# A change to a kernel

A Trainium2 kernel in Tile for eight cores. Each change is traced through the code before it is run; then its result is given, and at the end why.

## The inputs

From the reference program:

~~~python
kernel_name = 'mk_recurrent_d1_jaxref_r8_fd75f4'
~~~

The reference program's inputs, by name, type and shape, before any split over the cores:

~~~text
L0_attn_hidden: bfloat16 [2, 1024, 128]
L0_attn_norm1_w: bfloat16 [128]
L0_attn_norm2_w: bfloat16 [128]
L0_attn_g_wq: bfloat16 [128, 128]
L0_attn_g_kv_down: bfloat16 [128, 32]
L0_attn_g_k_up: bfloat16 [32, 32]
L0_attn_g_v_up: bfloat16 [32, 32]
L0_attn_g_wo: bfloat16 [128, 128]
L0_attn_l_wq: bfloat16 [128, 128]
L0_attn_l_wk: bfloat16 [128, 32]
L0_attn_l_wv: bfloat16 [128, 32]
L0_attn_l_wo: bfloat16 [128, 128]
L0_ffn_router_weight: bfloat16 [8, 128]
L0_ffn_router_bias: bfloat16 [8]
L0_ffn_gate_up_proj: bfloat16 [8, 512, 128]
L0_ffn_gate_up_proj_bias: bfloat16 [8, 512]
L0_ffn_down_proj: bfloat16 [8, 128, 256]
L0_ffn_down_proj_bias: bfloat16 [8, 128]
~~~

## The kernel

This version passes the check below.

~~~python
import numpy as np
import ml_dtypes
import concourse.bass as bass
from concourse import mybir
F32 = mybir.dt.float32
I32 = mybir.dt.int32
BF = mybir.dt.bfloat16
AF = mybir.ActivationFunctionType
ALU = mybir.AluOpType
AX = mybir.AxisListType
CORES = ("core_a", "core_b", "hbm")
G4 = ("core_b", "hbm")
GROUPS = [list(range(8))]
def input_shard_spec():
    return {
        "L0_attn_hidden": ("core_a", None, None),
        "L0_attn_g_wq": (None, G4),
        "L0_attn_g_k_up": (None, G4),
        "L0_attn_g_v_up": (None, G4),
        "L0_ffn_gate_up_proj": (CORES, None, None),
        "L0_ffn_gate_up_proj_bias": (CORES, None),
        "L0_ffn_down_proj": (CORES, None, None),
    }
def _rope_table(pos, base):
    inv = 1.0 / base ** (np.arange(0, 8, 2, dtype=np.float32) / np.float32(8))
    ang = pos[:, None].astype(np.float32) * inv[None, :].astype(np.float32)
    c, s = np.cos(ang), np.sin(ang)
    C = np.repeat(c, 2, axis=1)
    S = np.stack([-s, s], axis=-1).reshape(len(pos), 8)
    return np.stack([C, S], axis=1).astype(np.float32)
def _tables():
    g = _rope_table(np.arange(1024), 1000000.0).reshape(8, 128, 2, 8).transpose(1, 0, 2, 3)
    l = _rope_table(np.arange(288), 10000.0).reshape(3, 96, 2, 8).transpose(1, 0, 2, 3)
    cons = np.zeros((128, 176), np.float32)
    cons[:, :128] = g.reshape(128, 128)
    cons[:96, 128:] = l.reshape(96, 48)
    per = np.zeros((8, 128, 336), ml_dtypes.bfloat16)
    flags = np.zeros((8, 128, 8), np.float32)
    for c in range(8):
        b, j = divmod(c, 4)
        flags[c, :, 4 * b:4 * b + 4] = 1.0
        for kt, (q0, w) in enumerate(QW):
            kk = 96 * kt + np.arange(96)[:, None]
            qq = q0 + np.arange(w)[None, :]
            d = qq - kk
            m = (d >= 0) & (d < 32)
            if j == 0:
                m &= kk >= 32
            per[c, :96, QOFF[kt]:QOFF[kt] + w] = m
    per[:, :, 320:336] = flags.view(ml_dtypes.bfloat16)
    return cons, per
QW = ((32, 96), (96, 128), (192, 96))
QOFF = (0, 96, 224)
SCALE = float(1 / np.sqrt(8))
PMAX = float(7.0 * (1.0 + np.tanh(0.851 * 7.0)))
LATE = 5
def kernel(tc, ins, outs):
    nc = tc.nc
    cons_np, per_np = _tables()
    dr = dict(cons=nc.inline_tensor(cons_np, name="ropec"), per=nc.inline_tensor(per_np, name="percore"))
    with tc.sbuf_pool(name="sb", bufs=1) as sb, tc.sbuf_pool(name="wk", bufs=2) as wk, \
            tc.psum_pool(name="ps", bufs=1) as ps:
        aw = sb.tile([128, 8, 768], BF, name="aw")
        got = sb.tile([32, 8, 288], BF, name="got")
        ao = sb.tile([128, 2, 8, 128], BF, name="ao")
        with tc.manual_schedule():
            with tc.collective(replica_groups=GROUPS, shared_outs=[aw[:], got[:], ao[:, 0], ao[:, 1]], sems=4) as cc:
                _body(tc, nc, ins, outs[0], dr, sb, wk, ps, cc, aw, got, ao)
def _body(tc, nc, ins, out, dr, sb, wk, ps, cc, aw, got, ao):
    V, A, T, P = nc.vector, nc.scalar, nc.tensor, nc.gpsimd
    x = ins["L0_attn_hidden"][0]
    r_w, r_a, r_o0, r_o1 = cc.sems
    def S_(dt=F32, n=1024):
        return ps.tile([128, n], dt, name="s", tag="s", bufs=2)
    def F_(dt=F32, n=512):
        return ps.tile([128, n], dt, name="f", tag="f", bufs=3)
    def tl(shape, dt, name):
        return sb.tile(shape, dt, name=name)
    def fill(eng, ap, val):
        two = np.array([val, val], ml_dtypes.bfloat16).view(np.float32)[0]
        eng.memset(ap.bitcast(F32), float(two))
    xa = tl([128, 8, 128], BF, "xa")
    xr = x.rearrange("(t p) d -> p t d", p=128)
    n1 = tl([128, 1], BF, "n1")
    wg = tl([128, 64], BF, "wg")
    kvu = tl([32, 16], BF, "kvu")
    cons = tl([128, 176], F32, "cons")
    nc.sync.dma_start(out=xa[:, 0:4], in_=xr[:, 0:4])
    nc.scalar.dma_start(out=n1[:], in_=ins["L0_attn_norm1_w"][:].unsqueeze(1))
    nc.sync.dma_start(out=wg[:, 32:64], in_=ins["L0_attn_g_kv_down"][:, :])
    nc.scalar.dma_start(out=wg[:, 0:32], in_=ins["L0_attn_g_wq"][:, :])
    nc.sync.dma_start(out=kvu[:, 0:8], in_=ins["L0_attn_g_k_up"][:, :])
    nc.scalar.dma_start(out=kvu[:, 8:16], in_=ins["L0_attn_g_v_up"][:, :])
    nc.sync.dma_start(out=xa[:, 4:8], in_=xr[:, 4:8])
    nc.sync.dma_start(out=cons[:], in_=dr["cons"][:, :])
    tabg = cons[:, 0:128].rearrange("p (t c d) -> p t c d", t=8, c=2)
    tabl = cons[0:96, 128:176].rearrange("p (t c d) -> p t c d", t=3, c=2)
    we = tl([128, 4, 128], BF, "we")
    wd = tl([128, 256], BF, "wd")
    gub = tl([128, 4], BF, "gub")
    nc.sync.dma_start(out=we[:], in_=ins["L0_ffn_gate_up_proj"][0].rearrange("(c p) d -> p c d", p=128))
    nc.sync.dma_start(out=gub[:], in_=ins["L0_ffn_gate_up_proj_bias"][0].rearrange("(c p) -> p c", p=128))
    nc.sync.dma_start(out=wd[:], in_=ins["L0_ffn_down_proj"][0])
    pid = nc.sync.partition_id()
    j = pid % 4
    xf = tl([128, 2, 128], BF, "xf")
    nc.sync.dma_start(out=xf[:], in_=x[bass.ds(j * 256, 256), :].rearrange("(t p) d -> p t d", p=128))
    xh = tl([32, 128], BF, "xh")
    nc.sync.dma_start(out=xh[:], in_=x[bass.ds((j * 256 + 992) % 1024, 32), :])
    rw = tl([8, 128], BF, "rw")
    nc.sync.dma_start(out=rw[:], in_=ins["L0_ffn_router_weight"][:, :])
    rb = tl([1, 8], BF, "rb")
    nc.sync.dma_start(out=rb[:], in_=ins["L0_ffn_router_bias"][:].unsqueeze(0))
    db = tl([8, 128], BF, "db")
    nc.sync.dma_start(out=db[:], in_=ins["L0_ffn_down_proj_bias"][:, :])
    per = tl([128, 336], BF, "per")
    nc.sync.dma_start(out=per[:], in_=dr["per"][bass.ds(pid, 1)].rearrange("o p f -> p (o f)"))
    flg = per[0:32, 320:336].bitcast(F32)
    wo4 = tl([32, 4, 128], BF, "wo4")
    nc.sync.dma_start(out=wo4[:], in_=ins["L0_attn_g_wo"].rearrange("(g p) d -> p g d", p=32))
    n2 = tl([128, 1], BF, "n2")
    nc.sync.dma_start(out=n2[:], in_=ins["L0_attn_norm2_w"][:].unsqueeze(1))
    wl = tl([128, 192], BF, "wl")
    nc.sync.dma_start(out=wl[:, 0:128], in_=ins["L0_attn_l_wq"][:, :])
    nc.sync.dma_start(out=wl[:, 128:160], in_=ins["L0_attn_l_wk"][:, :])
    nc.sync.dma_start(out=wl[:, 160:192], in_=ins["L0_attn_l_wv"][:, :])
    wo2 = tl([128, 128], BF, "wo2")
    nc.sync.dma_start(out=wo2[:], in_=ins["L0_attn_l_wo"][:, :])
    onec = tl([128, 1], BF, "onec")
    V.memset(onec[:], 1.0)
    scr = tl([128, 2], F32, "scr")
    A.activation(scr[:, 0:1], onec[:], AF.Sqrt)
    wm = tl([128, 512], BF, "wm")
    fill(V, wm[:], 0.0)
    eye = tl([128, 128], BF, "eye")
    fill(P, eye[:], 0.0)
    P.affine_select(out=eye[:], in_=eye[:], compare_op=ALU.not_equal, fill=1.0, base=0,
                    pattern=[[-1, 128]], channel_multiplier=1)
    cen = tl([128, 128], BF, "cen")
    V.tensor_scalar(cen[:], eye[:], -1.0 / 128, None, op0=ALU.add)
    zq = tl([128, 8, 4, 32], BF, "zq")
    zk = tl([128, 8, 4, 32], BF, "zk")
    va = tl([128, 8, 16], BF, "va")
    fill(V, zq[:].rearrange("p t h d -> p (t h d)"), 0.0)
    fill(V, zk[:].rearrange("p t h d -> p (t h d)"), 0.0)
    fill(P, va[:].rearrange("p t d -> p (t d)"), 1.0)
    cm = tl([128, 128], BF, "cm")
    fill(P, cm[:], 0.0)
    P.affine_select(out=cm[:], in_=cm[:], compare_op=ALU.is_ge, fill=-30000.0, base=0,
                    pattern=[[1, 128]], channel_multiplier=-1)
    kz = tl([128, 4, 1024], BF, "kz")
    eyef = tl([128, 128], F32, "eyef")
    P.tensor_copy(eyef[:], eye[:])
    one = tl([1, 128], BF, "one")
    P.memset(one[:], 1.0)
    mine = tl([32, 8, 288], BF, "mine")
    P.memset(mine[:, :, 0:32], 0.0)
    w2 = tl([128, 352], BF, "w2")
    n2f = tl([128, 1], F32, "n2f")
    wo8 = tl([32, 8, 128], BF, "wo8")
    zl = tl([96, 3, 4, 4, 32], BF, "zl")
    zlk = tl([96, 3, 4, 32], BF, "zlk")
    vl = tl([96, 3, 4, 160], BF, "vl")
    ol = tl([96, 160], BF, "ol")
    vl40 = vl[:].rearrange("p t g (i s) -> p t g i s", s=40)
    ol40 = ol[:].rearrange("p (i s) -> p i s", s=40)
    fill(P, zl[:].rearrange("p t i g d -> p (t i g d)"), 0.0)
    fill(P, zlk[:].rearrange("p t g d -> p (t g d)"), 0.0)
    fill(P, ol[:], 0.0)
    P.memset(ol40[:, :, 0:8], 1.0)
    fill(P, vl[:].rearrange("p t g c -> p (t g c)"), 0.0)
    acc = ps.tile([128, 512], F32, name="acc")
    def warm(n, w=512):
        for _ in range(n):
            T.matmul(acc[:, 0:w], lhsT=wm[:, 0:128], rhs=wm[:, 0:w], start=True, stop=True)
    def newton(y, u, p, n):
        it = wk.tile([128, 8], I32, name="rs_i")[0:p, 0:n]
        t1 = wk.tile([128, 8], F32, name="rs_t")[0:p, 0:n]
        V.tensor_single_scalar(it, u.bitcast(I32), 1, op=ALU.arith_shift_right)
        yield
        V.tensor_scalar(it, it, -1.0, float(0x5F3759DF), op0=ALU.mult, op1=ALU.add)
        yield
        y0 = it.bitcast(F32)
        for k in range(2):
            V.tensor_tensor(t1, y0, y0, op=ALU.mult)
            yield
            V.scalar_tensor_tensor(t1, t1, -0.5, u, op0=ALU.mult, op1=ALU.mult)
            yield
            V.scalar_tensor_tensor(y, t1, 1.5, y0, op0=ALU.add, op1=ALU.mult)
            yield
            y0 = y
    warm(4)
    mn = tl([128, 128], BF, "mn")
    V.tensor_scalar(mn[:], cen[:], n1[:], None, op0=ALU.mult)
    pw = F_()
    T.matmul(pw[0:32, 64:192], lhsT=wg[:, 32:64], rhs=mn[:], start=True, stop=True)
    T.matmul(pw[:, 0:32], lhsT=mn[:], rhs=wg[:, 0:32], start=True, stop=True)
    kdT = tl([32, 128], BF, "kdT")
    A.copy(kdT[:], pw[0:32, 64:192])
    w1 = tl([128, 88], BF, "w1")
    xT = tl([128, 1024], BF, "xT")
    qT = tl([128, 1024], BF, "qT")
    kT = tl([128, 1024], BF, "kT")
    st = tl([128, 11, 6], F32, "st")
    mv = tl([128, 11, 2], F32, "mv")
    uu = tl([128, 8, 6], F32, "uu")
    t5 = tl([128, 8], F32, "t5")
    rr = tl([128, 8, 6], F32, "rr")
    uo = tl([128, 3], F32, "uo")
    ro = tl([128, 3], F32, "ro")
    nm = tl([128, 3], F32, "nm")
    P.memset(uo[:], 1.0)
    sq = tl([128, 8, 40], F32, "sq")
    ra = tl([128, 8, 40], F32, "ra")
    rb_ = tl([128, 8, 40], F32, "rb_")
    ms = tl([128, 8, 5], F32, "ms")
    H = (slice(0, 4), slice(4, 8))
    qk4 = lambda ap: ap.rearrange("p t (h d) -> p t h d", d=8)
    tb = lambda hf, c: tabg[:, H[hf], c].unsqueeze(2).to_broadcast([128, 4, 5, 8])
    def xt_front(hf):
        p = F_(BF, 1024)
        for t in range(4):
            T.transpose(p[:, t * 128:(t + 1) * 128], xa[:, 4 * hf + t], eye[:])
        return p
    def stats(hf):
        for t in range(4 * hf, 4 * hf + 4):
            V.bn_stats(st[:, t], xa[:, t])
        for t in range(4 * hf, 4 * hf + 4):
            V.bn_aggr(mv[:, t], st[:, t])
    ppv = [S_()[:, 0:512].rearrange("p (t c) -> p t c", t=4) for _ in range(2)]
    def proj(hf):
        for t in range(4):
            T.matmul(ppv[hf][:, t, 0:88], lhsT=xT[:, (4 * hf + t) * 128:(4 * hf + t + 1) * 128], rhs=w1[:],
                     start=True, stop=True)
        A.activation(sq[:, H[hf]], ppv[hf][:, :, 0:40], AF.Square)
    p0 = xt_front(0)
    A.copy(xT[:, 0:512], p0[:, 0:512])
    stats(0)
    T.matmul(pw[:, 32:48], lhsT=kdT[:], rhs=kvu[:], start=True, stop=True)
    sw_in = pw[:, 0:40].rearrange("p (c two) -> p c two", two=2)
    sw_out = w1[:, 40:80].rearrange("p (c two) -> p c two", two=2)
    V.tensor_copy(sw_out[:, :, 0], sw_in[:, :, 1])
    V.tensor_copy(sw_out[:, :, 1], sw_in[:, :, 0])
    V.tensor_copy(w1[:, 0:40], pw[:, 0:40])
    V.tensor_copy(w1[:, 80:88], pw[:, 40:48])
    proj(0)
    p1 = xt_front(1)
    A.copy(xT[:, 512:1024], p1[:, 0:512])
    stats(1)
    proj(1)
    wc = tl([128, 4, 128], BF, "wc")
    P.tensor_tensor(wc[:], we[:], we[:, :, 0:1].to_broadcast([128, 4, 128]), op=ALU.subtract)
    P.tensor_copy(wc[:, 0:2, 0:1], gub[:, 0:2].unsqueeze(2))
    P.tensor_scalar(wc[:, 2:4, 0:1], gub[:, 2:4].unsqueeze(2), 1.0, None, op0=ALU.add)
    fill(P, kz[:].rearrange("p h n -> p (h n)"), 0.0)
    mw = tl([128, 768], BF, "mw")
    pe = F_(BF, 1024)
    for c in range(2):
        T.transpose(pe[:, 512 + c * 128:512 + (c + 1) * 128], wd[:, c * 128:(c + 1) * 128], eye[:])
    for c in range(4):
        T.transpose(pe[:, c * 128:(c + 1) * 128], wc[:, c], eye[:])
    V.tensor_reduce(ms[:, H[0]], qk4(sq[:, H[0]]), axis=AX.X, op=ALU.add)
    V.tensor_tensor(qk4(ra[:, H[0]]), qk4(ppv[0][:, :, 0:40]), tb(0, 0), op=ALU.mult)
    V.tensor_scalar(uu[:, :, 5], mv[:, 0:8, 1], 1.0 + 1e-6, 1e-11, op0=ALU.mult, op1=ALU.add)
    V.tensor_reduce(ms[:, H[1]], qk4(sq[:, H[1]]), axis=AX.X, op=ALU.add)
    V.tensor_scalar(t5[:], uu[:, :, 5], 1e-6, None, op0=ALU.mult)
    V.tensor_tensor(qk4(rb_[:, H[0]]), qk4(ppv[0][:, :, 40:80]), tb(0, 1), op=ALU.mult)
    V.scalar_tensor_tensor(uu[:, :, 0:5], ms[:], 0.125, t5[:].unsqueeze(2).to_broadcast([128, 8, 5]),
                           op0=ALU.mult, op1=ALU.add)
    P.tensor_tensor(ra[:, H[0]], ra[:, H[0]], rb_[:, H[0]], op=ALU.add)
    A.activation(rr[:], uu[:], AF.Sqrt)
    A.activation(scr[:, 1:2], onec[:], AF.Exp)
    A.copy(mw[:], pe[:, 0:768])
    inc_w = cc.remote_dma_broadcast_einops(aw[:], mw[:], remote_sem=r_w, repeat="R p f -> S p R f")
    V.tensor_tensor(qk4(ra[:, H[1]]), qk4(ppv[1][:, :, 0:40]), tb(1, 0), op=ALU.mult)
    rf = rr[:].rearrange("p t c -> p (t c)")
    V.reciprocal(rf, rf)
    def norm_k(hf):
        V.tensor_tensor(zk[:, H[hf], :, 0:8], ra[:, H[hf], 32:40].unsqueeze(2).to_broadcast([128, 4, 4, 8]),
                        rr[:, H[hf], 4:5].unsqueeze(3).to_broadcast([128, 4, 4, 8]), op=ALU.mult)
    def norm_q(hf, eng=V):
        eng.tensor_tensor(zq[:, H[hf], :, 0:8], qk4(ra[:, H[hf]])[:, :, 0:4],
                          rr[:, H[hf], 0:4].unsqueeze(3).to_broadcast([128, 4, 4, 8]), op=ALU.mult)
    def norm_v(hf):
        V.tensor_tensor(va[:, H[hf], 0:8], ppv[hf][:, :, 80:88],
                        rr[:, H[hf], 5:6].to_broadcast([128, 4, 8]), op=ALU.mult)
    def turn(hf, z):
        pk = F_(BF, 1024)
        for t in range(4):
            T.transpose(pk[:, t * 128:(t + 1) * 128], z[:, 4 * hf + t].rearrange("p h d -> p (h d)"), eye[:])
        return pk
    norm_k(0)
    pk = turn(0, zk)
    norm_q(0)
    pq = turn(0, zq)
    A.copy(kT[:, 0:512], pk[:, 0:512])
    norm_v(0)
    for t in range(2):
        V.bn_stats(st[:, 8 + t], xf[:, t])
    V.bn_stats(st[0:32, 10], xh[:])
    V.tensor_copy(qT[:, 0:512], pq[:, 0:512])
    V.tensor_tensor(qk4(rb_[:, H[1]]), qk4(ppv[1][:, :, 40:80]), tb(1, 1), op=ALU.mult)
    norm_v(1)
    V.tensor_tensor(ra[:, H[1]], ra[:, H[1]], rb_[:, H[1]], op=ALU.add)
    norm_k(1)
    norm_q(1)
    xn = tl([128, 3, 128], F32, "xn")
    for t in range(2):
        V.bn_aggr(mv[:, 8 + t], st[:, 8 + t])
    V.bn_aggr(mv[0:32, 10], st[0:32, 10])
    V.tensor_scalar(uo[:, 0:2], mv[:, 8:10, 1], 1e-5, None, op0=ALU.add)
    V.tensor_scalar(uo[0:32, 2:3], mv[0:32, 10:11, 1], 1e-5, None, op0=ALU.add)
    for _ in newton(ro[:], uo[:], 128, 3):
        pass
    for t in range(2):
        V.tensor_scalar(xn[:, t], xf[:, t], mv[:, 8 + t, 0:1], ro[:, t:t + 1],
                        op0=ALU.subtract, op1=ALU.mult)
    V.tensor_scalar(xn[0:32, 2], xh[:], mv[0:32, 10, 0:1], ro[0:32, 2:3], op0=ALU.subtract, op1=ALU.mult)
    def prep1():
        pk, pq = turn(1, zk), turn(1, zq)
        yield
        V.tensor_copy(kT[:, 512:1024], pk[:, 0:512])
        V.tensor_copy(qT[:, 512:1024], pq[:, 0:512])
        for h in range(4):
            nc.sync.dma_start(out=kz[32 * h:32 * h + 32, h], in_=kT[32 * h:32 * h + 32, :])
        yield
    xnT = tl([128, 288], BF, "xnT")
    xnF = tl([128, 256], BF, "xnF")
    xnTf = tl([128, 288], F32, "xnTf")
    rwT = tl([128, 8], F32, "rwT")
    top = tl([128, 2, 8], F32, "top")
    cw = tl([128, 2, 8], F32, "cw")
    ew = tl([128, 2, 8], F32, "ew")
    nmx = tl([128, 2], F32, "nmx")
    ssum = tl([128, 2], F32, "ssum")
    cwh = tl([128, 2, 8], F32, "cwh")
    cwb = tl([128, 2, 8], BF, "cwb")
    cT = tl([8, 256], BF, "cT")
    y = tl([128, 2, 128], F32, "y")
    hT = tl([128, 8, 2, 256], BF, "hT")
    gg = tl([128, 2, 128], F32, "gg")
    def own():
        prw = F_(BF, 1024)
        T.transpose(prw[:, 0:8], rw[:], eye[0:8, 0:8])
        pxn = F_()
        T.transpose(pxn[:, 0:32], xn[0:32, 2], eyef[0:32, 0:32])
        for t in range(2):
            T.transpose(pxn[:, 32 + t * 128:160 + t * 128], xn[:, t], eyef[:])
        yield
        V.tensor_copy(rwT[:], prw[:, 0:8])
        V.tensor_copy(xnTf[:], pxn[:, 0:288])
        V.tensor_copy(xnF[:], xnTf[:, 32:288])
        P.memset(xnF[0:1, :], 1.0)
        P.tensor_copy(xnT[:], xnTf[:])
        yield
        plg = F_()
        for t in range(2):
            T.matmul(plg[:, t * 8:t * 8 + 8], lhsT=xnTf[:, 32 + t * 128:160 + t * 128], rhs=rwT[:],
                     start=True, stop=False)
            T.matmul(plg[:, t * 8:t * 8 + 8], lhsT=one[0:1, :], rhs=rb[:], start=False, stop=True)
        for t in range(2):
            V.max(top[:, t], plg[:, t * 8:t * 8 + 8])
        P.tensor_scalar(nmx[:], top[:, :, 0], -1.0, None, op0=ALU.mult)
        yield
        for t in range(2):
            A.activation(ew[:, t], plg[:, t * 8:t * 8 + 8], AF.Exp, bias=nmx[:, t:t + 1])
        yield
        for t in range(2):
            V.scalar_tensor_tensor(cw[:, t], plg[:, t * 8:t * 8 + 8], top[:, t, 3:4], ew[:, t],
                                   op0=ALU.is_ge, op1=ALU.mult)
        V.tensor_reduce(ssum[:], cw[:], axis=AX.X, op=ALU.add)
        V.reciprocal(ssum[:], ssum[:])
        V.tensor_tensor(cwb[:], cw[:], ssum[:].unsqueeze(2).to_broadcast([128, 2, 8]), op=ALU.mult)
        V.tensor_scalar(ssum[:], ssum[:], 0.5, None, op0=ALU.mult)
        V.tensor_tensor(cwh[:], cw[:], ssum[:].unsqueeze(2).to_broadcast([128, 2, 8]), op=ALU.mult)
        yield
        pct = F_(BF, 1024)
        for t in range(2):
            T.transpose(pct[0:8, t * 128:(t + 1) * 128], cwb[:, t], eye[:])
        V.tensor_copy(cT[:], pct[0:8, 0:256])
        yield
        py = F_()
        for t in range(2):
            T.matmul(py[:, t * 128:(t + 1) * 128], lhsT=cT[:, t * 128:(t + 1) * 128], rhs=db[:],
                     start=True, stop=True)
        V.tensor_copy(y[:], py[:, 0:256].rearrange("p (t d) -> p t d", t=2))
        yield
    def ffn():
        cc.wait_inc(r_w, inc_w, acquire=[aw[:]])
        pg, pu, po, th, uc, wide = {}, {}, {}, {}, {}, {}
        def st_a(e, dst, o):
            if e < LATE:
                dst[e] = F_()
            else:
                if o == 256:
                    wide[e] = S_()
                dst[e] = wide[e][:, 2 * o:2 * o + 512]
            for c in range(2):
                T.matmul(dst[e][:, c * 256:(c + 1) * 256], lhsT=aw[:, e, o + c * 128:o + (c + 1) * 128],
                         rhs=xnF[:], start=True, stop=True)
        def st_b(e):
            th[e] = wk.tile([128, 512], BF, name="th")
            A.activation(th[e][:], pg[e][:], AF.Tanh, scale=0.851)
            uc[e] = wk.tile([128, 512], BF, name="uc")
            if e < LATE:
                V.tensor_scalar(uc[e][:], pu[e][:], 8.0, -6.0, op0=ALU.min, op1=ALU.max)
            else:
                A.copy(uc[e][:], pu[e][:])
                V.tensor_scalar(uc[e][:], uc[e][:], 8.0, -6.0, op0=ALU.min, op1=ALU.max)
        def st_c(e):
            g = wk.tile([128, 512], BF, name="gm")
            V.scalar_tensor_tensor(g[:], th[e][:], 1.0, pg[e][:], op0=ALU.add, op1=ALU.mult)
            V.tensor_scalar(g[:], g[:], PMAX, None, op0=ALU.min)
            (P if e < LATE else V).tensor_tensor(hT[:, e].rearrange("p c n -> p (c n)"), g[:], uc[e][:], op=ALU.mult)
        def st_d(e):
            po[e] = F_()
            for t in range(2):
                for c in range(2):
                    T.matmul(po[e][:, t * 128:(t + 1) * 128], lhsT=hT[:, e, c, t * 128:(t + 1) * 128],
                             rhs=aw[:, e, 512 + c * 128:512 + (c + 1) * 128], start=(c == 0), stop=(c == 1))
        def st_e(e):
            if e < LATE:
                for t in range(2):
                    V.scalar_tensor_tensor(y[:, t], po[e][:, t * 128:(t + 1) * 128], cwh[:, t, e:e + 1], y[:, t],
                                           op0=ALU.mult, op1=ALU.add)
                return
            yt = wk.tile([128, 2, 128], F32, name="yt")
            for t in range(2):
                A.activation(yt[:, t], po[e][:, t * 128:(t + 1) * 128], AF.Copy, scale=cwh[:, t, e:e + 1])
            P.tensor_tensor(y[:], y[:], yt[:], op=ALU.add)
        for e in range(LATE):
            st_a(e, pu, 256)
            if e > 1:
                st_e(e - 2)
            yield
            st_a(e, pg, 0)
            yield
            st_b(e)
            if e > 0:
                st_d(e - 1)
            yield
            st_c(e)
            yield
        yield "late"
        st_a(LATE, pu, 256)
        st_a(LATE, pg, 0)
        for k in range(LATE, 10):
            if k < 7:
                st_a(k + 1, pu, 256)
                st_a(k + 1, pg, 0)
            if k < 8:
                st_b(k)
            st_e(k - 2)
            if k < 8:
                st_c(k)
            if k < 9:
                st_d(k - 1)
        thy = tl([128, 2, 128], F32, "thy")
        A.activation(thy[:], y[:], AF.Tanh, scale=0.5)
        V.scalar_tensor_tensor(gg[:], thy[:], 1.0, y[:], op0=ALU.add, op1=ALU.mult)
        P.tensor_scalar(gg[:], gg[:], 0.5, None, op0=ALU.mult)
    def local_weights():
        P.tensor_copy(n2f[:], n2[:])
        P.tensor_scalar(w2[:, 0:160], wl[:, 0:160], n2f[:], None, op0=ALU.mult)
        P.tensor_scalar(w2[:, 320:352], wl[:, 160:192], n2f[:], None, op0=ALU.mult)
        w2i = w2[:, 0:160].rearrange("p (c two) -> p c two", two=2)
        w2s = w2[:, 160:320].rearrange("p (c two) -> p c two", two=2)
        yield
        P.tensor_copy(w2s[:, :, 0], w2i[:, :, 1])
        P.tensor_copy(w2s[:, :, 1], w2i[:, :, 0])
        yield
        for b in range(2):
            P.tensor_tensor(wo8[:, 4 * b:4 * b + 4], wo4[:],
                            flg[:, 4 * b:4 * b + 4].unsqueeze(2).to_broadcast([32, 4, 128]), op=ALU.mult)
            yield
    accv = acc[:, 0:288].rearrange("p (q h c) -> p q h c", q=8, h=4)
    att = tl([128, 8, 4, 8], BF, "att")
    rden = tl([128, 8, 4], F32, "rden")
    def score(qc, kb, hp):
        off = max(0, kb * 128 - qc * 512)
        w = 512 - off
        qs = qc * 512 + off
        sc = S_()
        scv = sc[:].rearrange("p (h c) -> p h c", h=2)
        diag = kb >= 4 * qc
        for i in range(2):
            h = 2 * hp + i
            rows = slice(32 * h, 32 * h + 32) if qc == 0 else slice(0, 128)
            kk = kT if qc == 0 else kz[:, h]
            T.matmul(scv[:, i, 0:w], lhsT=kk[rows, kb * 128:(kb + 1) * 128], rhs=qT[rows, qs:qs + w],
                     start=True, stop=not diag)
        if diag:
            for i in range(2):
                T.matmul(scv[:, i, 0:128], lhsT=eye[:], rhs=cm[:], start=False, stop=True)
        pt = wk.tile([128, 2, 512], BF, name="pt", bufs=5)
        A.activation(pt[:, :, 0:w], scv[:, :, 0:w], AF.Exp, scale=SCALE)
        return off, w, pt
    def close(jj):
        qs = slice(2 * jj, 2 * jj + 2)
        V.reciprocal(rden[:, qs], accv[:, qs, :, 8])
        V.tensor_tensor(att[:, qs], accv[:, qs, :, 0:8], rden[:, qs].unsqueeze(3).to_broadcast([128, 2, 4, 8]),
                        op=ALU.mult)
        yield
        pt = F_(BF, 1024)
        for t in range(2):
            T.transpose(pt[0:32, t * 128:(t + 1) * 128], att[:, 2 * jj + t].rearrange("p h d -> p (h d)"), eye[:])
        yield
        V.tensor_copy(mine[:, jj, 32:288], pt[0:32, 0:256])
        if jj < 3:
            V.tensor_copy(mine[:, jj + 1, 0:32], pt[0:32, 224:256])
        P.tensor_copy(mine[:, 4 + jj, 32:288], mine[:, jj, 32:288])
        if jj < 3:
            P.tensor_copy(mine[:, jj + 5, 0:32], mine[:, jj + 1, 0:32])
        yield
    g_p1, g_own, g_ffn, g_lw = prep1(), own(), ffn(), local_weights()
    steps = [(qc, kb, hp) for qc in range(2) for kb in range(4 * qc + 4) for hp in range(2)]
    plan = {0: [g_p1], 1: [g_p1], 2: [g_own], 3: [g_own], 4: [g_own]}
    for si in range(5, 24):
        plan[si] = [g_own, g_ffn, g_lw] if 8 <= si < 12 else [g_own, g_ffn]
    done = {}
    nxt = 0
    late = False
    for si, (qc, kb, hp) in enumerate(steps):
        while nxt < len(steps) and nxt <= si + 2:
            done[nxt] = score(*steps[nxt])
            nxt += 1
        off, w, pt = done.pop(si)
        for i in range(2):
            h = 2 * hp + i
            for q in reversed(range(off // 128, 4)):
                qt = 4 * qc + q
                T.matmul(accv[:, qt, h], lhsT=pt[:, i, q * 128 - off:(q + 1) * 128 - off], rhs=va[:, kb, 0:9],
                         start=(si == 0 and i == 0 and q == 3), stop=(kb == qt), skip_group_check=True)
        for g in plan[si]:
            if g is g_ffn:
                if not late:
                    late = next(g) == "late"
            else:
                next(g, None)
        if hp == 1 and kb >= 4 * qc and kb % 2 == 1:
            g = close(kb // 2)
            for d in range(3):
                plan.setdefault(si + d + (1 if si == 23 else 1), []).append(g)
    for si in range(24, 28):
        for g in plan.get(si, []):
            next(g, None)
    inc_a = cc.remote_dma_broadcast_einops(got[:], mine[:], remote_sem=r_a, rearrange="R p S f -> S p R f")
    for _ in g_lw:
        pass
    for _ in g_ffn:
        pass
    A.activation(scr[:, 0:1], onec[:], AF.Sqrt)
    px = F_()
    T.matmul(px[:, 0:288], lhsT=eye[:], rhs=xnT[:], start=True, stop=False)
    cc.wait_inc(r_a, inc_a, acquire=[got[:]])
    for r in range(8):
        T.matmul(px[:, 0:288], lhsT=wo8[:, r], rhs=got[:, r], start=False, stop=(r == 7))
    x1T = tl([128, 288], BF, "x1T")
    V.tensor_copy(x1T[:], px[:, 0:288])
    x1q = tl([128, 288], BF, "x1q")
    A.activation(x1q[:], px[:, 0:288], AF.Square)
    pa, pb = S_(), S_()
    pl = [pa[0:96, 0:512], pa[0:96, 512:1024], pb[0:96, 0:512]]
    for t in range(3):
        T.matmul(pl[t][:, 0:352], lhsT=x1T[:, t * 96:(t + 1) * 96], rhs=w2[:], start=True, stop=True)
        T.matmul(pl[t][:, 352:353], lhsT=x1q[:, t * 96:(t + 1) * 96], rhs=onec[:], start=True, stop=True)
    sql = tl([96, 3, 160], F32, "sql")
    rl = tl([96, 3, 160], F32, "rl")
    rl2 = tl([96, 3, 160], F32, "rl2")
    ul = tl([96, 3, 21], F32, "ul")
    rrl = tl([96, 3, 21], F32, "rrl")
    msl = tl([96, 3, 20], F32, "msl")
    tl1 = tl([96, 3, 1], F32, "tl1")
    pv2 = pa[0:96].rearrange("p (t c) -> p t c", t=2)
    parts = ((slice(0, 2), pv2), (slice(2, 3), pb[0:96, 0:512].unsqueeze(1)))
    h8 = lambda ap: ap.rearrange("p t (h d) -> p t h d", d=8)
    for ts, pv in parts:
        A.activation(sql[:, ts], pv[:, :, 0:160], AF.Square)
    rope = []
    for ts, pv in parts:
        nt = ts.stop - ts.start
        tb = lambda c, ts=ts, nt=nt: tabl[:, ts, c].unsqueeze(2).to_broadcast([96, nt, 20, 8])
        rope.append(lambda ts=ts, pv=pv, tb=tb: V.tensor_tensor(h8(rl[:, ts]), h8(pv[:, :, 0:160]), tb(0), op=ALU.mult))
        rope.append(lambda ts=ts, pv=pv, tb=tb: V.tensor_tensor(h8(rl2[:, ts]), h8(pv[:, :, 160:320]), tb(1), op=ALU.mult))
    rope.append(lambda: P.tensor_tensor(rl[:], rl[:], rl2[:], op=ALU.add))
    rope[0]()
    for ts, pv in parts:
        V.tensor_scalar(ul[:, ts, 20:21], pv[:, :, 352:353], 1.0 / 128, 1e-6, op0=ALU.mult, op1=ALU.add)
    V.tensor_scalar(tl1[:], ul[:, :, 20:21], 1e-6, None, op0=ALU.mult)
    V.tensor_reduce(msl[:], h8(sql[:]), axis=AX.X, op=ALU.add)
    V.scalar_tensor_tensor(ul[:, :, 0:20], msl[:], 0.125, tl1[:].to_broadcast([96, 3, 20]),
                           op0=ALU.mult, op1=ALU.add)
    A.activation(rrl[:], ul[:], AF.Sqrt)
    A.activation(scr[:, 1:2], onec[:], AF.Exp)
    for f in rope[1:]:
        f()
    rlf = rrl[:].rearrange("p t c -> p (t c)")
    V.reciprocal(rlf, rlf)
    V.tensor_tensor(zlk[:, :, :, 0:8], rl[:, :, 128:160].rearrange("p t (g d) -> p t g d", g=4),
                    rrl[:, :, 16:20].unsqueeze(3).to_broadcast([96, 3, 4, 8]), op=ALU.mult)
    pk = F_(BF, 1024)
    for t in range(3):
        T.transpose(pk[:, t * 96:(t + 1) * 96], zlk[:, t].rearrange("p g d -> p (g d)"), eye[0:96, 0:96])
    klT = tl([128, 288], BF, "klT")
    A.copy(klT[:], pk[:, 0:288])
    for t in range(3):
        V.tensor_tensor(zl[:, t, :, :, 0:8].rearrange("p i g d -> p g i d"),
                        rl[:, t, 0:128].rearrange("p (g i d) -> p g i d", g=4, i=4),
                        rrl[:, t, 0:16].rearrange("p (g i) -> p g i", g=4).unsqueeze(3)
                        .to_broadcast([96, 4, 4, 8]), op=ALU.mult)
    pq = [F_(BF, 1024), F_(BF, 1024)]
    qlT = tl([128, 4, 288], BF, "qlT")
    for t in range(3):
        for i in range(4):
            o = (i % 2) * 288 + t * 96
            T.transpose(pq[i // 2][:, o:o + 96], zl[:, t, i].rearrange("p g d -> p (g d)"), eye[0:96, 0:96])
    vln = tl([96, 3, 32], BF, "vln")
    A.copy(qlT[:, 2:4].rearrange("p i n -> p (i n)"), pq[1][:, 0:576])
    V.tensor_copy(qlT[:, 0:2].rearrange("p i n -> p (i n)"), pq[0][:, 0:576])
    for t in range(3):
        V.tensor_scalar(vln[:, t], pl[t][:, 320:352], rrl[:, t, 20:21], None, op0=ALU.mult)
    P.tensor_copy(vl40[:, :, :, :, 0:8],
                  vln[:].rearrange("p t (g d) -> p t g d", g=4).unsqueeze(3).to_broadcast([96, 3, 4, 4, 8]))
    num, den = acc, F_()
    lsteps = [(kt, gh) for kt in range(3) for gh in range(2)]
    def lscore(kt, gh):
        q0, w = QW[kt]
        sc = S_()
        scv = sc[0:96].rearrange("p (g i c) -> p g i c", g=2, i=4)
        for i in range(4):
            for g2 in range(2):
                g = gh * 2 + g2
                T.matmul(scv[:, g2, i, 0:w], lhsT=klT[32 * g:32 * g + 32, kt * 96:(kt + 1) * 96],
                         rhs=qlT[32 * g:32 * g + 32, i, q0:q0 + w], start=True, stop=True)
        pt = wk.tile([96, 2, 4, 128], BF, name="ptl", bufs=5)
        A.activation(pt[:, :, :, 0:w], scv[:, :, :, 0:w], AF.Exp, scale=SCALE)
        mb = per[0:96, QOFF[kt]:QOFF[kt] + w].unsqueeze(1).unsqueeze(1).to_broadcast([96, 2, 4, w])
        V.tensor_tensor(pt[:, :, :, 0:w], pt[:, :, :, 0:w], mb, op=ALU.mult)
        return pt
    rdl = tl([128, 256], F32, "rdl")
    o2 = tl([128, 256], BF, "o2")
    fin = tl([128, 2, 128], F32, "fin")
    mo = tl([128, 2, 128], BF, "mo")
    incs = [None, None]
    def pv(kt, both):
        q0, w = QW[kt]
        for i in range(4):
            first = kt == 0 and i == 0
            last = kt == 2 and i == 3
            for dst, wt in ((num, lambda g: vl[:, kt, g, 32 * i:32 * i + 32]), (den, lambda g: ol[:, 32 * i:32 * i + 32])):
                for g in range(4):
                    T.matmul(dst[32 * g:32 * g + 32, q0 - 32:q0 - 32 + w], lhsT=wt(g),
                             rhs=both[g // 2][:, g % 2, i, 0:w], start=first, stop=last, skip_group_check=True)
    def divide(lo, hi):
        V.reciprocal(rdl[:, lo:hi], den[:, lo:hi])
        V.tensor_tensor(o2[:, lo:hi], num[:, lo:hi], rdl[:, lo:hi], op=ALU.mult)
    def finish(t, sem):
        pf = F_()
        T.matmul(pf[:, 0:128], lhsT=x1T[:, 32 + t * 128:160 + t * 128], rhs=eye[:], start=True, stop=False)
        T.matmul(pf[:, 0:128], lhsT=o2[:, t * 128:(t + 1) * 128], rhs=wo2[:], start=False, stop=True)
        V.tensor_tensor(fin[:, t], pf[:, 0:128], gg[:, t], op=ALU.mult)
        V.tensor_tensor(mo[:, t], fin[:, t], xf[:, t], op=ALU.add)
        incs[t] = cc.remote_dma_broadcast_einops(ao[:, t], mo[:, t], remote_sem=sem, repeat="R p f -> S p R f")
    a0, a1 = lscore(0, 0), lscore(0, 1)
    b0, b1 = lscore(1, 0), lscore(1, 1)
    pv(0, (a0, a1))
    c0, c1 = lscore(2, 0), lscore(2, 1)
    pv(1, (b0, b1))
    divide(0, 128)
    finish(0, r_o0)
    pv(2, (c0, c1))
    divide(128, 256)
    finish(1, r_o1)
    for t, sem in ((0, r_o0), (1, r_o1)):
        cc.wait_inc(sem, incs[t], acquire=[ao[:, t]])
        for b in range(2):
            (nc.sync if b == 0 else nc.scalar).dma_start(
                out=out[b].rearrange("(j t p) d -> p t j d", j=4, t=2)[:, t], in_=ao[:, t, 4 * b:4 * b + 4])
~~~

## The check

Each version is built for the chip and then run in the instruction-level simulator with its race detector on. The run must end, and the outputs must be finite and agree with the reference within bounds. A version can fail by a data race, a semaphore race, a deadlock, NaN or inf, wrong values, a read of memory that it has not written, or a refusal by the build. The simulator fills memory that was never written with NaN and refuses most reads of bytes that still belong to an earlier tile. Tile gives a tile its slot at its first write; tiles of one tag take their slots in the order in which the code first writes them, while other ready work may be reordered; a deadlock over slots is found when the kernel is built.

## Change 1, to the kernel above

~~~diff
--- before.py
+++ after.py
@@ -540,7 +540,7 @@
         if hp == 1 and kb >= 4 * qc and kb % 2 == 1:
             g = close(kb // 2)
             for d in range(3):
-                plan.setdefault(si + d + (1 if si == 23 else 1), []).append(g)
+                plan.setdefault(si + d + (1 if si == 23 else 2), []).append(g)
     for si in range(24, 28):
         for g in plan.get(si, []):
             next(g, None)
~~~

### Trace

1. The diff has one hunk. The offset in `plan.setdefault(si + d + (1 if si == 23 else 1), [])` becomes 2 when si is not 23. It moves the three segments of `close(0)`, `close(1)` and `close(2)` one step later; `close(3)` stays. It touches `acc` reads, `att`, `mine`, and when the PSUM tile `pt = F_(BF, 1024)` of tag "f" (`bufs=3`) is first written and released.

2. Step numbers. `steps` gives si 0..7 for qc=0 and 8..23 for qc=1. The guard `hp == 1 and kb >= 4 * qc and kb % 2 == 1` fires at si 3, 7, 19 and 23. Old segments: 4-6, 8-10, 20-22, 24-26. New segments: 5-7, 9-11, 21-23, 24-26. Is any segment dropped? `plan[23]` runs inside the loop and 24..26 run in `range(24, 28)`, so every segment still precedes the broadcast of `mine`.

3. Does a late read of `accv` see further accumulation? `close(0)` reads q tiles 0 and 1. At kb=2, off=256 and the q loop covers 2 and 3 only, so those columns are final after si 3. At si 9 the matmuls write tiles 4..7, while `close(1)` reads 2 and 3. `close(2)` at si 21 reads 4 and 5, and kb=6 has off=256, hence tiles 6 and 7. The columns are settled, and Tile serializes the shared bank between PE and V. Closed.

4. `mine`: `close(jj)` writes block jj from column 32 and block jj+1 below column 32. Different closes write disjoint ranges, so lateness changes no value. Closed.

5. Tag "f" has three slots; four live tiles cannot be held. Within a step, `plan[si]` runs g_own, g_ffn, g_lw, then the appended close. Count for the new schedule:
   - si 4: g_own writes `plg`. Live: plg.
   - si 5: g_own reads plg on A; g_ffn writes pu0; close(0) does its V part only. Live: plg, pu0.
   - si 6: g_own's `scalar_tensor_tensor` on plg is its last read, so plg goes. g_ffn writes pg0. close(0) segment 2 transposes into `pt`. Live: pu0, pg0, pt, all three slots.
   - si 7: g_own comes first, with `pct = F_(BF, 1024)` and `T.transpose(pct[0:8, ...], cwb[:, t], eye[:])`. This is a fourth tile.

6. Which instruction frees a slot for `pct`? pu0: `V.tensor_scalar(uc[e][:], pu[e][:], 8.0, -6.0, ...)` in `st_b(0)`, traced after g_own in si 7. pg0: `st_c(0)` on V, in si 8. pt: `V.tensor_copy(mine[:, jj, 32:288], pt[0:32, 0:256])`, at the end of si 7. All three final reads are V instructions. Ahead of them in V's order stands `V.tensor_copy(cT[:], pct[0:8, 0:256])`, which needs the transposes that wait for the slot.
   The cycle: PE transpose waits for a slot; every slot waits for a V read; those V reads follow the cT copy; the cT copy waits for the PE transpose. The Trainium skill states that the VectorE queue is strict FIFO.

7. Could the builder hoist the `uc` clamp above the cT copy? It is independent of pct, so a free scheduler could. The body, however, sits under `with tc.manual_schedule():`, whose name implies the written order; its implementation is not printed. That is the one remaining doubt.

8. Does the old timing reach the same count? There pt is written in si 5 (live plg, pu0, pt), plg goes at the start of si 6, pg0 enters (pu0, pt, pg0), and pt is released at the end of si 6. At si 7 pct makes pu0, pg0, pct: exactly three. The old phase fits with nothing spare.

9. Remaining places. New si 10: pu1, pg1, pt, three. si 11: `st_b(1)` frees pu1, then po0 enters: pg1, po0, pt, three, and pt goes. New si 22: pu4, pg4, pt. si 23: pu4 goes, po3 enters, pt goes. si 25: pg4, po3, and close(3)'s pt. All fit. Only si 7 exceeds three.

10. Weighing: values, `acc` ordering and `mine` remain sound. The fourth "f" tile at si 7 is independent of timing if V keeps written order, and such a cycle over slots is found at build. A deadlock is forecast, with hoisting of the `uc` clamp as one route to a pass.

Verdict before the run: it deadlocks (chance of passing: 8 in 100).

### Result

The version deadlocked.

~~~text
concourse.bass_interp.DeadlockException: Deadlock detected!
Tile f_519 (needed by I-520, InstMatmult from kernel.py::379) is waiting for a slot of tag 'f' (without tag= or offset=, a tile's tag is its name) of pool 'ps' (bufs=3); all of that tag's slots are held by f_487, f_506, f_509.
If the tiles on a line above must be live at the same time, raise bufs= for their tag or give some of them another tag.
Core 0, ins I-521, InstMatmult from kernel.py::379 deadlocked waiting for instruction I-520, InstMatmult from kernel.py::379 to start in instruction I-521
Core 0, ins I-522, InstTensorCopy from kernel.py::380 deadlocked waiting for instruction I-521, InstMatmult from kernel.py::379 to complete in instruction I-522
Core 0, ins I-522, InstTensorCopy from kernel.py::380 deadlocked waiting for instruction I-520, InstMatmult from kernel.py::379 to complete in instruction I-522
Core 0, ins I-526, InstTensorScalarPtr from kernel.py::406 deadlocked waiting for instruction I-522, InstTensorCopy from kernel.py::380 to start in instruction I-526
Core 0, ins I-527, InstTensorCopy from kernel.py::508 deadlocked waiting for instruction I-526, InstTensorScalarPtr from kernel.py::406 to start in instruction I-527
Core 0, ins I-528, InstTensorCopy from kernel.py::510 deadlocked waiting for instruction I-527, InstTensorCopy from kernel.py::508 to start in instruction I-528
Core 0, ins I-529, InstTensorCopy from kernel.py::511 deadlocked waiting for instruction I-527, InstTensorCopy from kernel.py::508 to complete in instruction I-529
Core 0, ins I-530, InstTensorCopy from kernel.py::513 deadlocked waiting for instruction I-528, InstTensorCopy from kernel.py::510 to complete in instruction I-530
Core 0, ins I-530, InstTensorCopy from kernel.py::513 deadlocked waiting for instruction I-529, InstTensorCopy from kernel.py::511 to start in instruction I-530
Core 0, ins I-532, InstMatmult from kernel.py::490 deadlocked waiting for instruction I-521
~~~

## Why change 1 failed

Another version passed the same check. Against the failing version:

~~~diff
--- before.py
+++ after.py
@@ -540,7 +540,7 @@
         if hp == 1 and kb >= 4 * qc and kb % 2 == 1:
             g = close(kb // 2)
             for d in range(3):
-                plan.setdefault(si + d + (1 if si == 23 else 2), []).append(g)
+                plan.setdefault(si + d + (1 if si == 23 else 3), []).append(g)
     for si in range(24, 28):
         for g in plan.get(si, []):
             next(g, None)
~~~

The message shows one fourth tile: a matmul, I-520, needs f_519 of tag "f" (`bufs=3`) while f_487, f_506 and f_509 hold all slots. Following the code, f_519 is `pct`, and the holders are pu0, pg0 and close(0)'s `pt`, by the recount below the only "f" tiles live at that point.

With offset 2, `close(0)` runs at si 5 to 7. pu0 enters at si 5; at si 6 pg0 and `pt` enter. At si 7 g_own comes first and transposes into `pct`. The frees come later on V: pu0 by the clamp `V.tensor_scalar(uc[e][:], pu[e][:], ...)` in si 7, `pt` by the second `mine` copy in si 7 (the one under `if jj < 3`), pg0 by `st_c(0)` in si 8. All follow `V.tensor_copy(cT[:], pct[0:8, 0:256])`, which waits for the transposes. The message shows this chain: I-522 waits for I-520 and I-521, I-526 for I-522, I-527 for I-526.

The rule, slots freed by readers in written order under `tc.manual_schedule()`, comes from the code and the message's chain.

Originally `pt` came at si 5 and was gone after si 6, so si 7 held pu0, pg0 and `pct`. Offset 3 moves `pt` to si 7 after g_own and g_ffn, when `pct` and pu0 have readers already queued. This cures it.

On a chip. The build stops while the instructions are being ordered, so no program exists and nothing reaches a chip.

The trace in hindsight. Steps 5 and 6 decided it: the per-step count of live "f" tiles and the V order behind the cT copy. Recounted: si 6 ends with pu0, pg0 and `pt`, so `pct` at si 7 is the fourth, and old si 7 (step 8) had exactly three.

One detail of step 6 is wrong: it names the copy to `mine[:, jj, 32:288]` as the final read of `pt`, but for close(0) the copy to `mine[:, jj + 1, 0:32]` under `if jj < 3` reads `pt` after it. That copy is also a V instruction behind the cT copy, so the cycle is unchanged. 

Step 7 left open whether the builder might hoist the `uc` clamp. The message settles it: I-526, the clamp by its place between the cT copy and the `mine` copy, waits for I-522 to start. Step 7 rested on the unprinted implementation of `tc.manual_schedule()`.

The three-tile counts of step 9 recount correctly.

To carry over. When a change moves a generator's step in an interleaved plan under manual scheduling, recount the live tiles of each shared tag at every step, and check that a tile's slot is freed by a reader written before the next tile's own reader on that engine.
